# A change to a kernel

A Trainium2 kernel in raw Bass. Each change is traced through the code before it is run; then its result is given, and at the end why.

## The inputs

From the reference program:

~~~python
kernel_name = 'mk_decoder_preln_d4_seqx_r8_66ca7a'
~~~

The reference program's inputs, by name, type and shape:

~~~text
x: float32 [1, 1024, 128]
ctx_1024: float32 [1, 6404, 128]
mask_SxS_bc0: bool [1024, 1024]
mask_BxSxS2_if1: int32 [1, 1024, 6404]
mask_BxS2_bk0: bool [1, 6404]
mask_BxS2_if0: int32 [1, 6404]
L0_attn_Wq: float32 [128, 128]
L0_attn_Wk: float32 [32, 128]
L0_attn_Wv: float32 [32, 128]
L0_attn_Wp: float32 [128, 128]
L0_attn_q_gain: float32 [16]
L0_xattn_Wq: float32 [128, 128]
L0_xattn_Wk: float32 [128, 128]
L0_xattn_Wv: float32 [128, 128]
L0_xattn_hist_W: float32 [128, 256]
L0_xattn_hist_b: float32 [256]
L0_xattn_hist_ln_g: float32 [256]
L0_xattn_hist_ln_b: float32 [256]
L0_xattn_ctx_W1: float32 [256, 64]
L0_xattn_ctx_b1: float32 [64]
L0_xattn_ctx_W2: float32 [64, 1]
L0_xattn_ctx_b2: float32 [1]
L0_xattn_kg_W1: float32 [256, 128]
L0_xattn_kg_b1: float32 [128]
L0_xattn_kg_ln_g: float32 [128]
L0_xattn_kg_ln_b: float32 [128]
L0_xattn_kg_W2: float32 [128, 144]
L0_xattn_kg_b2: float32 [144]
L0_xattn_proj_W: float32 [128, 128]
L0_xattn_proj_b: float32 [128]
L0_ffn_Wg: float32 [128, 8]
L0_ffn_W1: float32 [8, 128, 256]
L0_ffn_W2: float32 [8, 256, 128]
L1_attn_time_decay: float32 [128]
L1_attn_time_first: float32 [128]
L1_attn_time_mix_k: float32 [1, 1, 128]
L1_attn_time_mix_v: float32 [1, 1, 128]
L1_attn_time_mix_r: float32 [1, 1, 128]
L1_attn_W_key: float32 [128, 128]
L1_attn_W_value: float32 [128, 128]
L1_attn_W_receptance: float32 [128, 128]
L1_attn_W_output: float32 [128, 128]
L1_xattn_Wq: float32 [128, 128]
L1_xattn_Wk: float32 [128, 128]
L1_xattn_Wv: float32 [128, 128]
L1_xattn_Wo: float32 [128, 128]
L1_xattn_bo: float32 [128]
L1_ffn_W1: float32 [128, 512]
L1_ffn_b1: float32 [512]
L1_ffn_W2: float32 [512, 128]
L1_ffn_b2: float32 [128]
L2_attn_w_qkv: float32 [384, 128]
L2_attn_w_out: float32 [128, 128]
L2_attn_b_out: float32 [128]
L2_attn_proj: float32 [8, 16, 128]
L2_xattn_q_w: float32 [128, 128]
L2_xattn_q_b: float32 [128]
L2_xattn_kv_w: float32 [128, 256]
L2_xattn_kv_b: float32 [256]
L2_xattn_proj_w: float32 [128, 128]
L2_xattn_proj_b: float32 [128]
L2_ffn_gate_w: bfloat16 [32, 128]
L2_ffn_bias: float32 [32]
L2_ffn_W1: bfloat16 [32, 128, 64]
L2_ffn_W3: bfloat16 [32, 128, 64]
L2_ffn_W2: bfloat16 [32, 64, 128]
L2_ffn_sw1: bfloat16 [64, 128]
L2_ffn_sw3: bfloat16 [64, 128]
L2_ffn_sw2: bfloat16 [128, 64]
L3_attn_Wq: float32 [4, 128, 128]
L3_attn_Wk: float32 [4, 128, 128]
L3_attn_Wv: float32 [4, 128, 128]
L3_attn_Wg: float32 [4, 128, 128]
L3_attn_Wo: float32 [4, 128, 128]
L3_attn_W1: float32 [4, 128, 256]
L3_attn_W2: float32 [4, 256, 128]
L3_attn_ln_scale: float32 [128]
L3_attn_ln_bias: float32 [128]
L3_attn_gn_scale: float32 [4, 128]
L3_attn_gn_bias: float32 [4, 128]
L3_xattn_Wk: float32 [128, 128]
L3_xattn_bk: float32 [128]
L3_xattn_Wv: float32 [128, 128]
L3_xattn_bv: float32 [128]
L3_xattn_Wq: float32 [128, 128]
L3_xattn_bq: float32 [128]
L3_xattn_Woff: float32 [80, 128]
L3_xattn_boff: float32 [80]
L3_xattn_Wo: float32 [128, 128]
L3_xattn_bo: float32 [128]
L3_ffn_W1: float32 [8, 128, 512]
L3_ffn_b1: float32 [8, 512]
L3_ffn_W2: float32 [8, 512, 128]
L3_ffn_b2: float32 [8, 128]
~~~

## The kernel

This version passes the check below. Parts that the changes do not touch are left out, as marked.

~~~python
from contextlib import ExitStack
import concourse.bass as bass
from concourse import mybir
P = 128
T = 1024
NT = T // P
D = 128
H = 16
HD = D // H
S = 6404
KT = (S + P - 1) // P
SP = KT * P
BANK = 512
NBANK = 8
# ... lines 15 to 25 left out
class InOrder:
    def __init__(self, eng, sem, base=0):
        self.eng, self.sem, self.base, self.n = eng, sem, base, 0
    def step(self, ins):
        ins.then_inc(self.sem, 1)
        self.n += 1
        self.eng.wait_ge(self.sem, self.base + self.n)
# ... lines 33 to 42 left out
    def sb(self, name, shape, dt=F32):
        return self.ctx.enter_context(self.nc.sbuf_tensor(self.unique(name), shape, dt))
    def sem(self, name):
        sem = self.nc.alloc_semaphore(self.unique(name))
        Stage.used.append(sem)
        return sem
# ... lines 49 to 58 left out
def bc(ap, shape):
    while ap.ndim < len(shape):
        ap = ap.unsqueeze(ap.ndim)
    return ap.to_broadcast(list(shape))
# ... lines 63 to 68 left out
    def sb(self, name, shape, dt=F32):
# ... lines 70 to 75 left out
def setup(k, need):
# ... lines 77 to 81 left out
    with Stage(nc) as s:
# ... lines 83 to 99 left out
        def _(sp):
# ... lines 101 to 103 left out
            for i, (n, r) in enumerate(sw):
                dst = wb_rows[0:r, wide[n], :] if n in wide else w_rows[0:r, i, :]
                sp.dma_start(dst, dr[n]).then_inc(loaded, 16)
# ... lines 107 to 111 left out
        def _(dve):
# ... lines 113 to 122 left out
            for i, (src, dst, r) in enumerate(pieces):
                dve.wait_ge(turned, i + 1)
                nc.vector.tensor_copy(dst, k.ps[0:src.shape[1], i % NBANK, 0:r]).then_inc(kept, 1)
        @block.tensor
        def _(pe):
# ... lines 128 to 130 left out
            for i, (src, dst, r) in enumerate(pieces):
                if i >= NBANK:
                    pe.wait_ge(kept, i - NBANK + 1)
                nc.tensor.transpose(k.ps[0:src.shape[1], i % NBANK, 0:r], src, k.ident[0:r, 0:r]).then_inc(turned, 1)
# ... lines 135 to 182 left out
def load(k, pairs):
    nc = k.nc
    with Stage(nc) as t:
# ... lines 186 to 188 left out
        def _(sp):
            with nc.allow_non_contiguous_dma("a few small vectors lie by partition"):
                for dst, src in pairs:
                    sp.dma_start(dst, src).then_inc(loaded, 16)
            sp.wait_ge(loaded, 16 * len(pairs))
def row(k, name, n, at=0):
    return k.dram[name][at:at + n].partition_broadcast(P)
def project(k, srcT, tiles, w, n, dst, bias=None, act=None):
# ... lines 197 to 199 left out
    with Stage(nc) as s:
# ... lines 201 to 213 left out
        def _(dve):
            for g, ts in enumerate(groups):
                dve.wait_ge(product, g + 1)
                src = k.ps[:, g % NBANK, 0:len(ts) * n].rearrange("p (t n) -> p t n", n=n)
                out = dst[:, ts[0]:ts[0] + len(ts), :]
                if bias is None:
                    nc.vector.tensor_copy(out, src).then_inc(kept, 1)
                else:
                    nc.vector.tensor_tensor(out, src, mid(bias, len(ts)), ALU.add).then_inc(kept, 1)
# ... lines 223 to 239 left out
def project_add(k, srcT, w, bias=None):
    nc = k.nc
    with Stage(nc) as s:
# ... lines 243 to 254 left out
        def _(dve):
            o = InOrder(dve, order)
            for b in range(2):
                part = k.x[:, 4 * b:4 * b + 4, :]
# ... lines 259 to 341 left out
def hash_ffn(k):
# ... lines 343 to 346 left out
    with Stage(nc) as s:
# ... lines 348 to 356 left out
        with Stage(nc) as g:
# ... lines 358 to 365 left out
            def _(dve):
# ... lines 367 to 381 left out
                o.step(nc.vector.tensor_tensor(eq[:], mid(k.iota[:, 0:E], NT), bc(a[:], [P, NT, E]), ALU.is_equal))
# ... lines 383 to 386 left out
def floor(o, nc, out, a, tmp):
    o.step(nc.vector.tensor_scalar(out[:], a[:], ROUND, -ROUND, ALU.add, ALU.add))
    o.step(nc.vector.tensor_tensor(tmp[:], out[:], a[:], ALU.is_gt))
    o.step(nc.vector.tensor_tensor(out[:], out[:], tmp[:], ALU.subtract))
def choice_ffn(k):
# ... lines 392 to 396 left out
    with Stage(nc) as s:
# ... lines 398 to 404 left out
        with Stage(nc) as g:
# ... lines 406 to 440 left out
            def _(dve):
                o = InOrder(dve, order)
# ... lines 443 to 445 left out
                nc.vector.tensor_tensor(cand[:], lg, bc(red[:], [P, NT, E]), ALU.subtract).then_inc(shifted, 1)
# ... lines 447 to 449 left out
                nc.vector.tensor_tensor(probs[:], probs[:], bc(red[:], [P, NT, E]), ALU.mult).then_inc(probs_ready, 1)
# ... lines 451 to 460 left out
                o.step(nc.vector.tensor_tensor(sel[:], sel[:], bc(red[:], [P, NT, E]), ALU.max))
# ... lines 462 to 465 left out
                o.step(nc.vector.tensor_tensor(cand[:], cand[:], bc(red[:], [P, NT, E]), ALU.is_equal))
# ... lines 467 to 469 left out
                o.step(nc.vector.tensor_tensor(cand[:], cand[:], bc(red[:], [P, NT, E]), ALU.is_equal))
# ... lines 471 to 479 left out
def time_mix_average(k, mixed):
    nc, dr = k.nc, k.dram
    with Stage(nc) as s:
# ... lines 483 to 487 left out
        rest = s.sb("rest", [P, 3])
# ... lines 489 to 529 left out
        def _(dve):
            o = InOrder(dve, order)
# ... lines 532 to 536 left out
            o.step(nc.vector.tensor_scalar(rest[:], col[:, 2:5], -1.0, 1.0, ALU.mult, ALU.add))
            for i in range(3):
                o.step(nc.vector.tensor_scalar(mixed[:, i, :], hs[:, 0:T], rest[:, i:i + 1], None, ALU.mult))
# ... lines 540 to 550 left out
            o.step(nc.vector.scalar_tensor_tensor(out=keep[:], in0=m[:, 0:T], scalar=decay[:, 1:2], in1=m[:, 1:T + 1],
                                                  op0=ALU.add, op1=ALU.subtract))
            nc.vector.tensor_tensor(new[:], kk, m[:, 1:T + 1], ALU.subtract).then_inc(to_power, 1)
            o.step(nc.vector.tensor_scalar(uk[:], kk, col[:, 1:2], None, ALU.add))
            o.step(nc.vector.tensor_tensor(top[:], uk[:], m[:, 0:T], ALU.max))
            o.step(nc.vector.tensor_tensor(c1[:], m[:, 0:T], top[:], ALU.subtract))
            nc.vector.tensor_tensor(c2[:], uk[:], top[:], ALU.subtract).then_inc(to_power, 1)
# ... lines 558 to 571 left out
def linear_attention(k):
# ... lines 573 to 575 left out
    with Stage(nc) as s:
# ... lines 577 to 611 left out
        with Stage(nc) as g:
# ... lines 613 to 622 left out
            scores = g.sem("scores")
            prod_ready = g.sem("prod_ready")
            sums = g.sem("sums")
# ... lines 626 to 628 left out
            def _(pe):
                for h in range(HH):
# ... lines 631 to 644 left out
                    last.then_inc(scores, 1)
# ... lines 646 to 651 left out
                    last.then_inc(sums, 1)
# ... lines 653 to 658 left out
            def _(dve):
                o = InOrder(dve, order)
                o.step(nc.vector.memset(v1[:], 1.0))
                o.step(nc.vector.tensor_copy(v1[:, :, :, 0:HW], v[:].rearrange("p t (h d) -> p t h d", h=HH)))
                for h in range(HH):
# ... lines 664 to 667 left out
                    if h >= 1:
                        dve.wait_ge(scores, h)
                    nc.vector.scalar_tensor_tensor(out=feat[:], in0=both, scalar=0.0, in1=low[:],
                                                   op0=ALU.max, op1=ALU.add).then_inc(feat_ready, 1)
                    dve.wait_ge(scores, h + 1)
                    if h >= 1:
                        dve.wait_ge(sums, h)
# ... lines 675 to 681 left out
                    dve.wait_ge(sums, h + 1)
# ... lines 683 to 685 left out
                    nc.vector.tensor_tensor(out[:, :, h * HW:(h + 1) * HW], acc[:, :, 0:HW], bc(z[:], [P, NT, HW]),
# ... lines 687 to 728 left out
def retention_layer(k, i, table, within, powers_in, blocks, head_of):
    nc, dr = k.nc, k.dram
    HH, HW = 8, 16
    with Stage(nc) as s:
# ... lines 733 to 743 left out
        with Stage(nc) as g:
# ... lines 745 to 757 left out
            scores = g.sem("scores")
            prod_ready = g.sem("prod_ready")
            sums = g.sem("sums")
# ... lines 761 to 767 left out
            def _(dve):
                o = InOrder(dve, order)
                cos, sin = (table[:, a].unsqueeze(2).to_broadcast([P, NT, HH, 8]) for a in range(2))
                for j in range(2):
                    src = qkvg[:, :, j * D:(j + 1) * D]
                    x1, x2 = half(src, 0), half(src, 1)
                    o.step(nc.vector.tensor_tensor(four(t1), x1, cos, ALU.mult))
                    o.step(nc.vector.tensor_tensor(four(t2), x2, sin, ALU.mult))
                    o.step(nc.vector.tensor_tensor(half(rot[:, j], 0), four(t1), four(t2), ALU.subtract if j == 0 else ALU.add))
# ... lines 777 to 780 left out
                    else:
                        o.step(nc.vector.tensor_tensor(half(rot[:, j], 1), four(t2), four(t1), ALU.subtract))
# ... lines 783 to 803 left out
                for t in range(NT):
                    dve.wait_ge(scores, t + 1)
                    if t >= 2:
                        dve.wait_ge(sums, t - 1)
                    nc.vector.tensor_tensor(prod[:, t % 2], k.ps[:, 2 * (t % 2):2 * (t % 2) + 2, :].rearrange("p a (h n) -> p (a h) n", n=P),
                                            within[:], ALU.mult).then_inc(prod_ready, 1)
                for b in range(2):
                    dve.wait_ge(sums, 4 * b + 4)
# ... lines 812 to 814 left out
            def _(pe):
# ... lines 816 to 826 left out
                def weigh(t):
# ... lines 828 to 832 left out
                    last.then_inc(scores, 1)
                def add_up(t):
# ... lines 835 to 842 left out
                    last.then_inc(sums, 1)
# ... lines 844 to 848 left out
        with Stage(nc) as g:
# ... lines 850 to 865 left out
            def _(dve):
                o = InOrder(dve, order)
                o.step(nc.vector.tensor_reduce(red[:], y, AX.X, ALU.add))
                o.step(nc.vector.tensor_scalar(red[:], red[:], 1.0 / HW, None, ALU.mult))
                o.step(nc.vector.tensor_tensor(y, y, bc(red[:], [P, NT * HH, HW]), ALU.subtract))
# ... lines 871 to 875 left out
                o.step(nc.vector.tensor_tensor(y, y, bc(red[:], [P, NT * HH, HW]), ALU.mult))
# ... lines 877 to 883 left out
def routed_ffn(k):
# ... lines 885 to 887 left out
    PAIRS = E // 2
    normalise(k)
    with Stage(nc) as s:
        gateT = s.sb("gateT", [E, T])
        spread = s.sb("spread", [E, PAIRS, P])
        wa = s.sb("wa", [P, E, F])
        wb = s.sb("wb", [P, E, F])
        wc = s.sb("wc", [P, PAIRS, D])
        with Stage(nc) as g:
            raw = g.sb("raw", [P, 3, E * F], BF16)
            before = g.sb("before", [P, P])
            bias = g.sb("bias", [P, E])
            load(k, [(raw[:, 0, :].rearrange("p (e f) -> p e f", e=E), dr["L2_ffn_W1"].rearrange("e d f -> d e f")),
                     (raw[:, 1, :].rearrange("p (e f) -> p e f", e=E), dr["L2_ffn_W3"].rearrange("e d f -> d e f")),
                     (raw[:, 2, :].rearrange("p (e d) -> p e d", d=D), dr["L2_ffn_W2"].rearrange("(q b) i d -> (b i) q d", b=2)),
                     (before[:], dr["c_before"]), (bias[:], row(k, "L2_ffn_bias", E)), (spread[:], dr["c_spread"])])
            scores = g.sb("scores", [P, NT, E])
            keys = g.sb("keys", [P, NT, E])
# ... lines 906 to 926 left out
            def _(pe):
# ... lines 928 to 932 left out
                nc.tensor.matmul(k.ps[:, 1, 0:NT * E], before[:], sel[:].rearrange("p t e -> p (t e)"), start=True,
# ... lines 934 to 944 left out
            def _(act):
                act.wait_ge(logits, 1)
                nc.scalar.activation(scores[:].rearrange("p t e -> p (t e)"), k.ps[:, 0, 0:NT * E], ACT.Sigmoid).then_inc(sig, 1)
            @block.vector
            def _(dve):
                o = InOrder(dve, order)
                dve.wait_ge(sig, 1)
                o.step(nc.vector.tensor_tensor(keys[:], scores[:], mid(bias[:], NT), ALU.add))
                for t in range(NT):
                    o.step(nc.vector.max(top8[:, t, :], keys[:, t, :]))
                    o.step(nc.vector.max_index(place[:, t, :], top8[:, t, :], keys[:, t, :]))
                o.step(nc.vector.tensor_copy(placef[:], place[:]))
                for j in range(TOP):
                    dst = sel if j == 0 else eq
                    o.step(nc.vector.tensor_tensor(dst[:], mid(k.iota[:, 0:E], NT), bc(placef[:, :, j], [P, NT, E]), ALU.is_equal))
# ... lines 960 to 965 left out
                o.step(nc.vector.tensor_tensor(scores[:], scores[:], sel[:], ALU.mult))
                o.step(nc.vector.tensor_reduce(red[:], scores[:], AX.X, ALU.add))
                o.step(nc.vector.tensor_scalar(red[:], red[:], 1e-12, None, ALU.max))
                o.step(nc.vector.reciprocal(red[:], red[:]))
                o.step(nc.vector.tensor_tensor(scores[:], scores[:], bc(red[:], [P, NT, E]), ALU.mult))
                dve.wait_ge(counts, 1)
                o.step(nc.vector.tensor_scalar(eq[:].rearrange("p t e -> p (t e)"), k.ps[:, 1, 0:NT * E], float(PLACES), None, ALU.is_lt))
                nc.vector.tensor_tensor(sel[:], scores[:], eq[:], ALU.mult).then_inc(gate_ready, 1)
                dve.wait_ge(turned, 1)
                o.step(nc.vector.tensor_copy(gateT[:], k.ps[0:E, 2:4, :].rearrange("p a b -> p (a b)")))
        with Stage(nc) as g:
# ... lines 977 to 987 left out
            def _(pe):
                def up_products(q):
                    if q >= 1:
                        pe.wait_ge(hid_ready, q)
                    m = P if q < PAIRS else F
                    for b in range(2):
                        ht = k.hT[:, b * BANK:(b + 1) * BANK]
                        a1 = wa[:, 2 * q:2 * q + 2, :] if q < PAIRS else k.wT["L2_ffn_sw1"][:]
                        a3 = wb[:, 2 * q:2 * q + 2, :] if q < PAIRS else k.wT["L2_ffn_sw3"][:]
                        nc.tensor.matmul(k.ps[0:m, b, :], a1, ht, start=True, stop=True)
                        last = nc.tensor.matmul(k.ps[0:m, 2 + b, :], a3, ht, start=True, stop=True)
                        if q < PAIRS:
                            last = nc.tensor.matmul(k.ps[:, 4 + b, :], spread[:, q, :], gateT[:, b * BANK:(b + 1) * BANK],
                                                    start=True, stop=True)
                    last.then_inc(up, 1)
                def down_product(q):
                    pe.wait_ge(hid_ready, q + 1)
                    for t in range(NT):
                        m = P if q < PAIRS else F
                        w = wc[:, q, :] if q < PAIRS else k.wT["L2_ffn_sw2"][:]
                        last = nc.tensor.matmul(k.ps[:, 6 + t // 4, (t % 4) * P:(t % 4 + 1) * P],
                                                hid[0:m, q % 2, t * P:(t + 1) * P], w, start=(q == 0 and t % 4 == 0), stop=(q == PAIRS),
                                                skip_group_check=True)
                    last.then_inc(used, 1)
                for q in range(PAIRS + 1):
# ... lines 1013 to 1015 left out
                down_product(PAIRS)
            @block.scalar
            def _(act):
                for q in range(PAIRS + 1):
                    m = P if q < PAIRS else F
# ... lines 1021 to 1025 left out
            def _(dve):
                for q in range(PAIRS + 1):
                    m = P if q < PAIRS else F
# ... lines 1029 to 1033 left out
                    if q < PAIRS:
# ... lines 1035 to 1038 left out
                o = InOrder(dve, order)
                for b in range(2):
                    part = k.x[:, 4 * b:4 * b + 4, :]
                    dve.wait_ge(used, PAIRS + 1)
                    o.step(nc.vector.tensor_tensor(part, part, k.ps[:, 6 + b, :].rearrange("p (t d) -> p t d", d=D), ALU.add))
PARTS = 6
ONE = PARTS * HD
SHIFT = ONE + 1
ROWS = SHIFT + 3
SLOT = 64
LOW8 = -57344.0
LOWER = 2.0 ** 14
BYTE8 = 251.0
STEP8 = 2.0 ** -8
PAIRS = H // 2
def attend(k, tiles, q, keys, values, out, key_mask=None, mask8=None):
    nc = k.nc
    n_keys = tiles * P
    kgroups = [range(a, min(a + 8, tiles)) for a in range(0, tiles, 8)]
    chunks = [(a, min(a + BANK, n_keys)) for a in range(0, n_keys, BANK)]
    NC, NG = len(chunks), len(kgroups)
# ... lines 1060 to 1070 stand in the diff
            for p in range(1, PAIRS):
                phase(p, p % 2)
            return
        with eng.Fori(0, PAIRS // 2 - 1) as i:
            phase(2 * i + 1, 1)
            phase(2 * i + 2, 0)
        phase(PAIRS - 1, 1)
    with Stage(nc) as s:
        kstack = s.sb("kstack", [P, tiles, 2, SLOT], BF16)
        qstack = s.sb("qstack", [P, 2, NT, 2, SLOT], BF16)
        kturned = s.sb("kturned", [P, 2, n_keys], BF16)
        qturned = s.sb("qturned", [P, 2, T], BF16)
        vstack = s.sb("vstack", [P, 2, tiles, 2, HD + 1])
        left = s.sb("left", [P, max(tiles, NT), 2, HD])
        probs = s.sb("probs", [P, 4, T])
        maxima = s.sb("maxima", [P, 2 * NT, NC])
        shift = s.sb("shift", [P, 2 * NT])
        shift_left = s.sb("shift_left", [P, 2 * NT])
        empty = s.sb("empty", [P, 2, 2 * NT])
        sums = s.sb("sums", [P, BANK])
# ... lines 1091 to 1096 stand in the diff
        ring_filled = s.sem("ring_filled")
        ring_free = s.sem("ring_free")
        dve_order = s.sem("dve_order")
        shift_ready = s.sem("shift_ready")
        scores_filled = s.sem("scores_filled")
        probs_ready = s.sem("probs_ready")
        unit_done = s.sem("unit_done")
        sums_taken = s.sem("sums_taken")
        block = s.block()
        def ring(j):
# ... lines 1107 to 1168 stand in the diff
                bank = ring(j)
                pe.wait_ge(ring_free, base + max(j - 2, 0)) if not (isinstance(base, int) and base + max(j - 2, 0) == 0) else None
                turned = k.ps[:, bank, :].bitcast(BF16)
                if item[0] == "keys":
                    if item[1] == 0:
                        pe.wait_ge(stacks_ready, pp + 1)
                    for m, t in enumerate(kgroups[item[1]]):
                        last = nc.tensor.transpose(turned[:, m * P:(m + 1) * P],
                                                   kstack[:, t].rearrange("p a r -> p (a r)"), k.ident16[:])
                elif item[0] == "queries":
                    if item[1] == 1:
                        pe.wait_ge(shift_ready, pp + 1)
                    for t in range(NT):
                        last = nc.tensor.transpose(turned[:, t * P:(t + 1) * P],
                                                   qstack[:, par, t].rearrange("p a r -> p (a r)"), k.ident16[:])
                elif item[0] == "chunk":
                    _, a, t, c = item
                    if (a, t, c) == (0, 0, 0):
                        pe.wait_ge(ring_free, base + j)
                    lo, hi = chunks[c]
                    rows = slice(a * SLOT, a * SLOT + SHIFT)
                    last = nc.tensor.matmul(k.ps[:, bank, 0:hi - lo], qturned[rows, par, t * P:(t + 1) * P],
                                            kturned[rows, par, lo:hi], start=True, stop=True)
                else:
                    pe.wait_ge(sums_taken, 4 * (pp + 1))
                    for m in range(4):
                        last = nc.tensor.transpose(k.ps[:, bank, m * P:(m + 1) * P], sums[:, m * P:(m + 1) * P], k.ident[:])
                last.then_inc(ring_filled, 1)
            def scores(p, par, n):
                t, a = divmod(n, 2)
                if n >= 2 or not (isinstance(p, int) and p == 0):
                    pe.wait_ge(probs_ready, 2 * tiles * p + n - 1)
                rows = slice(a * SLOT, a * SLOT + ROWS)
                for b in range(2):
                    last = nc.tensor.matmul(k.ps[:, 2 * (n % 2) + b, :], kturned[rows, par, t * P:(t + 1) * P],
                                            qturned[rows, par, b * BANK:(b + 1) * BANK], start=True,
                                            stop=(mask8 is None), skip_group_check=True)
                    if mask8 is not None:
                        for m in range(4):
                            last = nc.tensor.matmul(k.ps[:, 2 * (n % 2) + b, m * P:(m + 1) * P],
                                                    mask8[:, 4 * b + m, t * P:(t + 1) * P], k.lower[:],
                                                    start=False, stop=True, skip_group_check=True)
                last.then_inc(scores_filled, 1)
            def weigh(p, par, t):
                if t == 0:
                    pe.wait_ge(values_ready, p + 1)
                    if not (isinstance(p, int) and p == 0):
                        pe.wait_ge(sums_taken, 4 * p)
                pe.wait_ge(probs_ready, 2 * tiles * p + 2 * t + 2)
                for a in range(2):
                    for b in range(2):
                        at = 32 * (2 * a + b)
                        last = nc.tensor.matmul(k.ps[at:at + HD + 1, 4, :], vstack[:, par, t, a, :],
                                                probs[:, (2 * tiles * par + 2 * t + a) % 4, b * BANK:(b + 1) * BANK],
                                                start=(t == 0), stop=(t == tiles - 1), skip_group_check=True)
                last.then_inc(unit_done, 1)
            for j, item in enumerate(prepare):
# ... lines 1226 to 1248 stand in the diff
        def _(act):
            def phase(p, par):
                first = isinstance(p, int) and p == 0
                for n in range(2 * tiles):
                    act.wait_ge(scores_filled, 2 * tiles * p + n + 1)
                    if n >= 4 or not first:
                        act.wait_ge(unit_done, tiles * p + n // 2 - 1)
                    nc.scalar.activation(probs[:, (2 * tiles * par + n) % 4, :], score_buffer(n), ACT.Exp,
# ... lines 1257 to 1263 stand in the diff
        @block.vector
        def _(dve):
            def ring_item(o, item, pp, par, base, j):
                bank = ring(j)
                dve.wait_ge(ring_filled, base + j + 1)
                turned = k.ps[:, bank, :].bitcast(BF16)
                if item[0] == "keys":
                    ts = kgroups[item[1]]
                    last = nc.vector.tensor_copy(kturned[:, par, ts[0] * P:(ts[-1] + 1) * P], turned[:, 0:len(ts) * P])
                elif item[0] == "queries":
                    last = nc.vector.tensor_copy(qturned[:, par, :], turned)
                elif item[0] == "chunk":
                    _, a, t, c = item
                    lo, hi = chunks[c]
                    dst = maxima[:, a * NT + t, c:c + 1]
                    if mask8 is None:
                        last = nc.vector.tensor_reduce(dst, k.ps[:, bank, 0:hi - lo], AX.X, ALU.max)
                    else:
                        if j >= 4:
                            dve.wait_ge(ring_free, base + j - 3)
                        last = nc.vector.tensor_tensor_reduce(junk[:, j % 4, 0:hi - lo], k.ps[:, bank, 0:hi - lo],
                                                              mask8[:, t, lo:hi].bitcast(mybir.dt.uint8), 1.0, -3.0e38,
                                                              ALU.subtract, ALU.max, dst)
                else:
                    acc = k.ps[:, bank, :].rearrange("p (m a b r) -> p a b m r", m=4, a=2, b=2)
                    inv = inverse[:].rearrange("p (a b m) -> p a b m", a=2, b=2)
                    o.step(nc.vector.reciprocal(inv, acc[:, :, :, :, HD]))
                    for a in range(2):
                        last = nc.vector.tensor_tensor(out[:, :, bass.ds(16 * pp + 8 * a, 8)].rearrange("p (b m) d -> p b m d", b=2),
                                                       acc[:, a, :, :, 0:HD], bc(inv[:, a], [P, 2, 4, HD]), ALU.mult)
                        if a == 0:
                            o.step(last)
                last.then_inc(ring_free, 1)
                if item == prepare[-2]:
                    dve.wait_ge(ring_free, base + j + 1)
                    place_shift(o, par)
            def place_shift(o, par):
                o.step(nc.vector.tensor_reduce(shift[:], maxima[:], AX.X, ALU.max, negate=True))
                if mask8 is not None:
                    o.step(nc.vector.tensor_scalar(empty[:, 0], shift[:], BYTE8 / 2, None, ALU.is_gt))
                    o.step(nc.vector.tensor_scalar(empty[:, 1], empty[:, 0], -1.0, 1.0, ALU.mult, ALU.add))
                    o.step(nc.vector.tensor_tensor(shift[:], shift[:], empty[:, 1], ALU.mult))
                    o.step(nc.vector.scalar_tensor_tensor(out=shift[:], in0=empty[:, 0], scalar=-LOW8 * LOWER, in1=shift[:],
                                                          op0=ALU.mult, op1=ALU.add))
                parts = [qstack[:, par, :, :, SHIFT + i].rearrange("p t a -> p a t") for i in range(3)]
                whole = shift[:].rearrange("p (a t) -> p a t", a=2)
                rest = shift_left[:].rearrange("p (a t) -> p a t", a=2)
                o.step(nc.vector.tensor_copy(parts[0], whole))
                o.step(nc.vector.tensor_tensor(rest, whole, parts[0], ALU.subtract))
# ... lines 1313 to 1318 stand in the diff
                ring_item(o, item, 0, 0, 0, j)
            assert o.n == PREP, o.n
# ... lines 1321 to 1330 stand in the diff
            p = PAIRS - 1
            ring_item(InOrder(dve, dve_order, before(p, PREP, 2) + 2), ("sums",), p, 1, before(p, G, 1) + 1, 0)
def context_turned(k, s):
    nc = k.nc
    ctxT = s.sb("ctxT", [P, SP])
    full, rest = S // P, S % P
    groups = [range(a, min(a + 4, KT)) for a in range(0, KT, 4)]
    with Stage(nc) as g:
        rows = g.sb("rows", [P, KT, D])
        loaded = [g.sem(f"loaded{i}") for i in range(5)]
        zeroed = g.sem("zeroed")
        turned = g.sem("turned")
        kept = g.sem("kept")
        block = g.block()
        cuts = [0, 16, 32, full]
        @block.sync
        def _(sp):
            sp.wait_ge(zeroed, 1)
            sp.dma_start(rows[0:rest, full, :], k.dram["ctx_1024"][0, full * P:S]).then_inc(loaded[3], 16)
            for i in range(3):
# ... lines 1351 to 1389 left out
def masked_attention(k):
    nc, dr = k.nc, k.dram
    normalise(k)
    with Stage(nc) as s:
# ... lines 1394 to 1420 left out
        keys = s.sb("keys", [P, KT, D])
        values = s.sb("values", [P, KT, D])
        with Stage(nc) as g:
            ctxT = context_turned(k, g)
            project(k, ctxT, KT, k.wT["L1_xattn_Wk"][:], D, keys)
            project(k, ctxT, KT, k.wT["L1_xattn_Wv"][:], D, values)
        attend(k, KT, q, keys, values, out, ends[:], mask8)
        turn(k, out, outT)
        project_add(k, outT, k.wT["L1_xattn_Wo"][:], bo[:])
def cross_attention(k):
    nc, dr = k.nc, k.dram
    normalise(k)
    with Stage(nc) as s:
# ... lines 1434 to 1441 left out
        full, rest = S // P, S % P
# ... lines 1443 to 1447 left out
        load(k, [(maskb[:, 0:full], dr["mask_BxS2_bk0"][0, 0:full * P].rearrange("(t p) -> p t", p=P)),
                 (maskb[0:rest, full:full + 1], dr["mask_BxS2_bk0"][0, full * P:S].rearrange("(p a) -> p a", a=1))])
# ... lines 1450 to 1458 left out
        keys = s.sb("keys", [P, KT, D])
        values = s.sb("values", [P, KT, D])
        with Stage(nc) as g:
            ctxT = context_turned(k, g)
            project(k, ctxT, KT, wkv[:, 0:D], D, keys, bias[:, 1, :])
            project(k, ctxT, KT, wkv[:, D:2 * D], D, values, bias[:, 2, :])
        attend(k, KT, q, keys, values, out, ends[:])
        turn(k, out, k.hT)
        project_add(k, k.hT, wo[:], bias[:, 3, :])
def quantise(k, src, dstT, scale):
    nc = k.nc
    with Stage(nc) as s:
# ... lines 1471 to 1478 left out
        def _(dve):
            o = InOrder(dve, order)
            o.step(nc.vector.tensor_reduce(scale[:], src[:], AX.X, ALU.max, apply_absolute_value=True))
            o.step(nc.vector.tensor_scalar(scale[:], scale[:], 1e-8, 1.0 / 127.0, ALU.max, ALU.mult))
            o.step(nc.vector.reciprocal(inv[:], scale[:]))
            o.step(nc.vector.tensor_tensor(whole[:], src[:], bc(inv[:], [P, NT, D]), ALU.mult))
# ... lines 1485 to 1496 left out
def ternary_attention(k):
    nc, dr = k.nc, k.dram
    KVH = 4
    KVD = KVH * HD
# ... lines 1501 to 1503 left out
    with Stage(nc) as s:
# ... lines 1505 to 1512 left out
        keys = s.sb("keys", [P, NT, D])
        values = s.sb("values", [P, NT, D])
        out = s.sb("out", [P, NT, D])
        with Stage(nc) as g:
            rows = g.sb("rows", [P, 4, D])
            later = g.sb("later", [P, P])
# ... lines 1519 to 1523 left out
            spread = g.sem("spread")
# ... lines 1525 to 1529 left out
            def _(sp):
# ... lines 1531 to 1534 left out
                sp.dma_start(later[:], dr["c_before"]).then_inc(loaded, 16)
            @block.vector
            def _(dve):
                o = InOrder(dve, order)
# ... lines 1539 to 1541 left out
                for t in range(NT):
                    if t:
                        o.step(nc.vector.memset(bytes8[:, t, 0:t * P], 0))
                    o.step(nc.vector.tensor_scalar(bytes8[:, t, t * P:(t + 1) * P], later[:], BYTE8, None, ALU.mult))
# ... lines 1546 to 1552 left out
                dve.wait_ge(spread, 1)
# ... lines 1554 to 1567 left out
            def _(pe):
                pe.wait_ge(summed, 1)
                nc.tensor.matmul(k.ps[:, 0, 0:4], k.ones[:], total[:], start=True, stop=True).then_inc(spread, 1)
                pe.wait_ge(rounded, 1)
                at = 0
                for i, (n, r) in enumerate(names):
                    last = nc.tensor.transpose(k.ps[:, 1, at:at + r], rows[0:r, i, :], k.ident[0:r, 0:r])
                    at += r
                last.then_inc(turned, 1)
        quantise(k, k.h, intT, scale)
        with Stage(nc) as g:
# ... lines 1579 to 1600 left out
            def _(dve):
                o = InOrder(dve, order)
                dve.wait_ge(product, 1)
                acc = k.ps[:, 0:4, :].rearrange("p b (j n) -> p (b j) n", j=2)
                o.step(nc.vector.tensor_tensor(q[:], acc[:, :, 0:D], bc(scale[:], [P, NT, D]), ALU.mult))
                o.step(nc.vector.tensor_tensor(small[:], acc[:, :, D:N], bc(scale[:], [P, NT, 2 * KVD]), ALU.mult))
                o.step(nc.vector.tensor_scalar(q[:], q[:], alpha[:, 0:1], None, ALU.mult))
                for i in range(2):
                    part = small[:, :, i * KVD:(i + 1) * KVD]
                    o.step(nc.vector.tensor_scalar(part, part, alpha[:, 1 + i:2 + i], None, ALU.mult))
# ... lines 1611 to 1619 left out
                for src, heads, at, fac in ((q[:], H, 0, var[:, :, 0:H]), (kk, KVH, D, var[:, :, H:H + KVH])):
                    src4 = src.rearrange("p t (h d) -> p t h d", d=HD)
                    dst4 = turn1[:, :, at:at + heads * HD].rearrange("p t (h d) -> p t h d", d=HD)
# ... lines 1623 to 1631 left out
                    o.step(nc.vector.tensor_tensor(dst4[:, :, :, half:HD], u2, u1, ALU.subtract))
# ... lines 1633 to 1635 left out
                for h in range(KVH):
                    for dst, src in ((keys, turn1[:, :, D + h * HD:D + (h + 1) * HD]),
                                     (values, small[:, :, KVD + h * HD:KVD + (h + 1) * HD])):
                        o.step(nc.vector.tensor_copy(dst[:, :, h * rep * HD:(h + 1) * rep * HD].rearrange("p t (r d) -> p t r d", d=HD),
                                                     src.unsqueeze(2).to_broadcast([P, NT, rep, HD])))
        attend(k, NT, q, keys, values, out, None, mask8)
        quantise(k, out, intT, scale)
        with Stage(nc) as g:
# ... lines 1644 to 1653 left out
            def _(dve):
                o = InOrder(dve, order)
                dve.wait_ge(product, 1)
                acc = k.ps[:, 0:2, :].rearrange("p b (j n) -> p (b j) n", j=4)
                o.step(nc.vector.tensor_tensor(out[:], acc, bc(scale[:], [P, NT, D]), ALU.mult))
                o.step(nc.vector.tensor_scalar(out[:], out[:], alpha[:, 3:4], None, ALU.mult))
                o.step(nc.vector.tensor_tensor(k.x[:], k.x[:], out[:], ALU.add))
def context_kernels(k, kern):
# ... lines 1662 to 1664 left out
    with Stage(nc) as s:
# ... lines 1666 to 1688 left out
        with Stage(nc) as g:
# ... lines 1690 to 1700 left out
            def _(dve):
                o = InOrder(dve, order)
                o.step(nc.vector.tensor_reduce(red[:], eh[:], AX.X, ALU.add))
                o.step(nc.vector.tensor_scalar(red[:], red[:], 1.0 / C, None, ALU.mult))
                nc.vector.tensor_tensor(eh[:], eh[:], bc(red[:], full), ALU.subtract).then_inc(centred, 1)
# ... lines 1706 to 1710 left out
                o.step(nc.vector.tensor_tensor(eh[:], eh[:], bc(red[:], full), ALU.mult))
# ... lines 1712 to 1722 left out
        with Stage(nc) as g:
# ... lines 1724 to 1760 left out
            def _(dve):
# ... lines 1762 to 1764 left out
                o = InOrder(dve, order)
# ... lines 1766 to 1768 left out
        with Stage(nc) as g:
# ... lines 1770 to 1787 left out
            def _(dve):
                o = InOrder(dve, order)
# ... lines 1790 to 1803 left out
                o.step(nc.vector.tensor_scalar(z[:], z[:], st[:, 1:2], None, ALU.subtract))
# ... lines 1805 to 1818 left out
                nc.vector.tensor_tensor(by_head, by_head, bc(red[:], [1, H, 9]), ALU.subtract).then_inc(to_act, 1)
# ... lines 1820 to 1822 left out
                nc.vector.tensor_tensor(by_head, by_head, bc(red[:], [1, H, 9]), ALU.mult).then_inc(to_pe, 1)
# ... lines 1824 to 1933 left out
def planes(k, qz, kT, v, kern, shifts, head8, keep, lose, out, WIN, NW):
    nc = k.nc
    with Stage(nc) as s:
# ... lines 1937 to 1943 left out
        cleared = s.sem("cleared")
# ... lines 1945 to 1947 left out
        scores = s.sem("scores")
# ... lines 1949 to 1955 left out
        sums = s.sem("sums")
# ... lines 1957 to 1962 left out
        def heads(eng, head, straight=False):
# ... lines 1964 to 1969 left out
            with eng.Fori(1, H // 2 - 1) as i:
# ... lines 1971 to 1974 left out
        def back(h, w, n):
            return (w - n) % NW, -1 if w < n else 0, not (isinstance(h, int) and h == 0 and w < n)
        @block.tensor
        def _(pe):
            def score(h, par, w, u):
# ... lines 1980 to 1982 left out
                if not (isinstance(u, int) and u == 0):
# ... lines 1984 to 1987 left out
                last.then_inc(scores, 1)
            def mix(par, w, u):
                nr, no = rows(w)
                pe.wait_ge(masked, u + 1)
                if not (isinstance(u, int) and u == 0):
# ... lines 1993 to 1999 left out
            def turn_powers(w, u):
                nr, no = rows(w)
                pe.wait_ge(powers, u + 1)
                if not (isinstance(u, int) and u == 0):
# ... lines 2004 to 2008 left out
            def weigh(h, w, u):
# ... lines 2010 to 2016 left out
                last.then_inc(sums, 1)
# ... lines 2018 to 2048 left out
        def _(dve):
            def prepare(h, par):
# ... lines 2051 to 2073 left out
            def keep_turned(w, u):
                nr, no = rows(w)
                dve.wait_ge(turned, u + 1)
                if not (isinstance(u, int) and u < 3):
                    dve.wait_ge(sums, u - 2)
                nc.vector.tensor_copy(powerT[:, w % 3, :, 0:no], two(4).rearrange("p (t n) -> p t n", n=P)[:, :, 0:no]).then_inc(turned_kept, 1)
            def finish(h, w, u):
                nr, no = rows(w)
                dve.wait_ge(sums, u + 1)
# ... lines 2083 to 2086 left out
            nc.vector.memset(plane[:, :, 0:1], 0.0).then_inc(cleared, 1)
            nc.vector.memset(plane[:, :, T + 1:T + 2], 0.0).then_inc(cleared, 1)
            dve.wait_ge(cleared, 2)
            prepare(0, 0)
            def head(h, par):
                for w in range(NW):
                    u = h * NW + w
                    nr, no = rows(w)
                    dve.wait_ge(scores, u + 1)
# ... lines 2096 to 2116 left out
def deformable_attention(k):
# ... lines 2118 to 2124 left out
    with Stage(nc) as s:
# ... lines 2126 to 2130 left out
        with Stage(nc) as g:
# ... lines 2132 to 2150 left out
            with Stage(nc) as f:
# ... lines 2152 to 2165 left out
                def _(dve):
                    both = bias[:].rearrange("p c (h d) -> p h c d", h=H)
                    for t in range(KT):
# ... lines 2169 to 2171 left out
                        for nb in range(2):
                            src = k.ps[:, 2 * (t % 4) + nb, 0:2 * D].rearrange("p (c h d) -> p h c d", c=2, h=H)
                            nc.vector.tensor_tensor(lines[:, t % 3, :, nb], src, both, ALU.add).then_inc(line_ready, 1)
                @block.sync
                def _(sp):
# ... lines 2177 to 2183 left out
                    def part(r, a):
                        return table[r:r + 1, :].rearrange("p (h a r) -> p h a r", h=H, a=2)[:, :, a, :]
                    for dst, src in ((table[0:1, :], zero[:]), (table[S + 2:S + 3, :], zero[:]), (part(1, 0), half), (part(S + 1, 1), half)):
                        sp.dma_start(dst, src).then_inc(stored[0], 16)
                    sp.wait_ge(stored[0], 16 * ((KT + 2) // 3 + 4))
        with Stage(nc) as g:
# ... lines 2190 to 2199 left out
            full, rest = S // P, S % P
# ... lines 2201 to 2207 left out
            with Stage(nc) as f:
# ... lines 2209 to 2212 left out
                spread = f.sem("spread")
                block = f.block()
                @block.tensor
                def _(pe):
                    pe.wait_ge(counted, 1)
                    nc.tensor.matmul(k.ps[:, 0, 0:1], k.ones[:], few[:, 0:1], start=True, stop=True).then_inc(spread, 1)
                @block.vector
                def _(dve):
# ... lines 2221 to 2223 left out
                    dve.wait_ge(spread, 1)
# ... lines 2225 to 2247 left out
def sampled_attention(k, qp, index, frac, table, NK, LINE):
# ... lines 2249 to 2251 left out
    with Stage(nc) as s:
# ... lines 2253 to 2266 left out
        def _(pool):
            for t in range(NT):
                if t >= 2:
                    pool.wait_ge(used, t - 1)
                for j in range(HK):
                    nc.gpsimd.indirect_dma_start(line[:, t % 2, j, :], None, lines_of,
                                                 bass.IndirectOffsetOnAxis(ap=index[:, t, j:j + 1], axis=0)).then_inc(gathered[t % 2], 16)
# ... lines 2274 to 2279 left out
        def _(dve):
            o = InOrder(dve, order)
            by_head = score[:].rearrange("p (h j) -> p h j", h=H)
            for t in range(NT):
# ... lines 2284 to 2286 left out
                nc.vector.tensor_tensor(far[:], line[:, t % 2, :, 2 * HD:LINE], bc(frac[:, 1, t, :], full), ALU.mult).then_inc(used, 1)
# ... lines 2288 to 2295 left out
                nc.vector.tensor_tensor(by_head, by_head, bc(red[:], [P, H, NK]), ALU.subtract).then_inc(shifted, 1)
# ... lines 2297 to 2381 left out
~~~

## The check

Each version is built for the chip and then run in the instruction-level simulator with its race detector on. The run must end, and the outputs must be finite and agree with the reference within bounds. A version can fail by a data race, a semaphore race, a deadlock, NaN or inf, wrong values, a read of memory that it has not written, or a refusal by the build. The simulator fills memory that was never written with NaN and refuses most reads of bytes that still belong to an earlier tile. The race detector takes semaphore waits and drains, with what follows from them, as order. Queue order serves between TensorE's matmuls and transposes, except in the row-tile case below; on another engine it does not order a compute instruction's write after an earlier compute instruction's read, whatever the distance. It also counts as data races, when nothing orders them, two engines on one PSUM bank and 32-partition quadrant, reads included; two matmuls from different row tiles of one tiling mode into one bank and quadrant; and two Pool instructions in which different Q7 cores both read or both write the same 16 partitions, the cores being counted from each operand's start partition. A wait on an engine's compute instruction covers its earlier compute instructions. Most reads of SBUF or PSUM bytes last written under another tensor's name are refused, padding included.

## Change 1, to the kernel above

~~~diff
--- before.py
+++ after.py
@@ -1060,11 +1060,18 @@
     prepare = ([("keys", g) for g in range(NG)] + [("queries", 0)] +
                [("chunk", a, t, c) for a in range(2) for t in range(NT) for c in range(NC)] + [("queries", 1)])
     G = len(prepare)
+    FILL = 3 * (tiles - (4 if tiles > 2 * NT else 1))
     STEPS = 6 + (4 if mask8 is not None else 0)
     def before(p, a, b):
         if isinstance(p, int) and p == 0:
             return a
         return 2 * a + (p - 1) * (a + b)
+    def items_of(p, par):
+        first, last = isinstance(p, int) and p == 0, isinstance(p, int) and p == PAIRS - 1
+        items = [] if last else [(item, p + 1, 1 - par) for item in prepare]
+        return items if first else items[:NG] + [(("sums",), p - 1, 1 - par)] + items[NG:]
+    def sums_place(p):
+        return 0 if isinstance(p, int) and p == PAIRS - 1 else NG
     def phases(eng, phase, straight=False):
         phase(0, 0)
         if straight:
@@ -1091,6 +1098,7 @@
         inverse = s.sb("inverse", [P, 2 * NT])
         junk = s.sb("junk", [P, 4, BANK], BF16)
         cleared = s.sem("cleared")
+        first_order = s.sem("first_order")
         pool_order = s.sem("pool_order")
         stacks_ready = s.sem("stacks_ready")
         values_ready = s.sem("values_ready")
@@ -1107,62 +1115,47 @@
             return 5 + j % 3
         def score_buffer(n):
             return k.ps[:, 2 * (n % 2):2 * (n % 2) + 2, :].rearrange("p a b -> p (a b)")
+        N_CLEAR = 6 + (key_mask is not None)
+        def split(e, o, src, stack, first, second, third, last_step=None):
+            rest = left[:, 0:src.shape[1]]
+            def slot(i):
+                return stack[:, :, :, i * HD:(i + 1) * HD]
+            o.step(e.tensor_copy(slot(first[0]), src))
+            o.step(e.tensor_tensor(rest, src, slot(first[0]), ALU.subtract))
+            o.step(e.tensor_copy(slot(second[0]), rest))
+            o.step(e.tensor_tensor(rest, rest, slot(second[0]), ALU.subtract))
+            o.step(e.tensor_copy(slot(third[0]), rest))
+            copies = [(slot(i), slot(part[0])) for part in (first, second, third) for i in part[1:]]
+            for dst, src2 in copies[:-1]:
+                o.step(e.tensor_copy(dst, src2))
+            return copies[-1]
+        per_pair = 2 * 8 - 1
+        def stacks(eng, e, o, pp, par):
+            src = keys[:, :, 16 * pp:16 * pp + 16].rearrange("p t (a d) -> p t a d", a=2)
+            dst, last = split(e, o, src, kstack, (0, 1, 2), (3, 4), (5,))
+            o.step(e.tensor_copy(dst, last))
+            src = q[:, :, 16 * pp:16 * pp + 16].rearrange("p t (a d) -> p t a d", a=2)
+            dst, last = split(e, o, src, qstack[:, par], (0, 3, 5), (1, 4), (2,))
+            e.tensor_copy(dst, last).then_inc(stacks_ready, 1)
+            eng.wait_ge(stacks_ready, pp + 1)
         @block.gpsimd
         def _(pool):
-            nc.gpsimd.memset(kstack[:], 0.0).then_inc(cleared, 1)
-            nc.gpsimd.memset(qstack[:], 0.0).then_inc(cleared, 1)
-            nc.gpsimd.memset(vstack[:], 1.0).then_inc(cleared, 1)
-            nc.gpsimd.memset(sums[:], 0.0).then_inc(cleared, 1)
-            pool.wait_ge(cleared, 4)
-            nc.gpsimd.memset(kstack[:, :, :, SHIFT:ROWS], 1.0).then_inc(cleared, 1)
-            nc.gpsimd.memset(qstack[:, :, :, :, ONE:ONE + 1], 1.0).then_inc(cleared, 1)
-            n_clear = 6
-            if key_mask is not None:
-                nc.gpsimd.tensor_copy(kstack[:, :, :, ONE], bc(key_mask, [P, tiles, 2])).then_inc(cleared, 1)
-                n_clear = 7
-            pool.wait_ge(cleared, n_clear)
-            def split(o, src, stack, first, second, third, last_step=None):
-                rest = left[:, 0:src.shape[1]]
-                def slot(i):
-                    return stack[:, :, :, i * HD:(i + 1) * HD]
-                o.step(nc.gpsimd.tensor_copy(slot(first[0]), src))
-                o.step(nc.gpsimd.tensor_tensor(rest, src, slot(first[0]), ALU.subtract))
-                o.step(nc.gpsimd.tensor_copy(slot(second[0]), rest))
-                o.step(nc.gpsimd.tensor_tensor(rest, rest, slot(second[0]), ALU.subtract))
-                o.step(nc.gpsimd.tensor_copy(slot(third[0]), rest))
-                copies = [(slot(i), slot(part[0])) for part in (first, second, third) for i in part[1:]]
-                for dst, src2 in copies[:-1]:
-                    o.step(nc.gpsimd.tensor_copy(dst, src2))
-                return copies[-1]
-            per_pair = 2 * 8 - 1
-            def stacks(pp, par):
-                o = InOrder(pool, pool_order, pp * per_pair)
-                src = keys[:, :, bass.ds(16 * pp, 16)].rearrange("p t (a d) -> p t a d", a=2)
-                dst, last = split(o, src, kstack, (0, 1, 2), (3, 4), (5,))
-                o.step(nc.gpsimd.tensor_copy(dst, last))
-                src = q[:, :, bass.ds(16 * pp, 16)].rearrange("p t (a d) -> p t a d", a=2)
-                dst, last = split(o, src, qstack[:, par], (0, 3, 5), (1, 4), (2,))
-                nc.gpsimd.tensor_copy(dst, last).then_inc(stacks_ready, 1)
-                pool.wait_ge(stacks_ready, pp + 1)
+            pool.wait_ge(cleared, N_CLEAR)
             def value_stack(pp, par):
-                src = values[:, :, bass.ds(16 * pp, 16)].rearrange("p t (a d) -> p t a d", a=2)
+                src = values[:, :, 16 * pp:16 * pp + 16].rearrange("p t (a d) -> p t a d", a=2)
                 nc.gpsimd.tensor_copy(vstack[:, par, :, :, 0:HD], src).then_inc(values_ready, 1)
+            def stacks_of(pp):
+                stacks(pool, nc.gpsimd, InOrder(pool, pool_order, (pp - 1) * per_pair), pp, pp % 2)
             value_stack(0, 0)
-            stacks(0, 0)
             value_stack(1, 1)
             pool.wait_ge(ring_filled, NG)
-            stacks(1, 1)
-            pool.wait_ge(unit_done, tiles)
-            value_stack(2, 0)
-            pool.wait_ge(ring_filled, G + NG)
-            stacks(2, 0)
-            def later(pp, par):
-                pool.wait_ge(ring_filled, before(pp - 2, G, 1) + 1 + NG)
-                stacks(pp, par)
+            pool.wait_ge(stacks_ready, 1)
+            stacks_of(1)
+            for pp in range(2, PAIRS):
+                pool.wait_ge(ring_filled, before(pp - 2, G, 1) + NG)
+                stacks_of(pp)
                 pool.wait_ge(unit_done, (pp - 1) * tiles)
-                value_stack(pp, par)
-            for pp in range(3, PAIRS):
-                later(pp, pp % 2)
+                value_stack(pp, pp % 2)
         @block.tensor
         def _(pe):
             def ring_item(item, pp, par, base, j):
@@ -1226,23 +1219,36 @@
                 ring_item(item, 0, 0, 0, j)
             def phase(p, par):
                 base = before(p, G, 1)
-                alone = isinstance(p, int)
-                items = [] if alone and p == 0 else [(("sums",), p - 1, 1 - par)]
-                if not (alone and p == PAIRS - 1):
-                    items += [(item, p + 1, 1 - par) for item in prepare]
-                pe.wait_ge(ring_free, base)
-                scores(p, par, 0)
-                scores(p, par, 1)
-                at = 0
-                for t in range(tiles):
-                    upto = len(items) * (t + 1) // tiles
+                items = items_of(p, par)
+                last_phase = isinstance(p, int) and p == PAIRS - 1
+                spread = items if last_phase else items[:-1]
+                at, third = 0, 0
+                def some_items():
+                    nonlocal at, third
+                    third += 1
+                    upto = min(len(spread), -(-len(spread) * third // FILL))
                     for j in range(at, upto):
                         ring_item(items[j][0], items[j][1], items[j][2], base, j)
                     at = upto
-                    if t + 1 < tiles:
+                for t in range(tiles):
+                    more = t + 1 < tiles
+                    some_items()
+                    if more:
                         scores(p, par, 2 * t + 2)
+                    some_items()
+                    if more:
                         scores(p, par, 2 * t + 3)
+                    some_items()
+                    if t == tiles - 2 and not last_phase:
+                        ring_item(items[-1][0], items[-1][1], items[-1][2], base, len(items) - 1)
+                    if not more and not last_phase:
+                        pe.wait_ge(ring_free, base + len(items))
+                        scores(p + 1, 1 - par, 0)
+                        scores(p + 1, 1 - par, 1)
                     weigh(p, par, t)
+            pe.wait_ge(ring_free, G)
+            scores(0, 0, 0)
+            scores(0, 0, 1)
             phases(pe, phase)
             ring_item(("sums",), PAIRS - 1, 1, before(PAIRS - 1, G, 1) + 1, 0)
         @block.scalar
@@ -1257,7 +1263,7 @@
                                          scale=(1.0 if mask8 is None else 1.0 / STEP8)).then_inc(probs_ready, 1)
                 act.wait_ge(unit_done, tiles * (p + 1))
                 if not first:
-                    act.wait_ge(ring_filled, before(p, G, 1) + 1)
+                    act.wait_ge(ring_filled, before(p, G, 1) + sums_place(p) + 1)
                 for j in range(4):
                     nc.scalar.copy(sums[32 * j:32 * j + HD + 1, :], k.ps[32 * j:32 * j + HD + 1, 4, :]).then_inc(sums_taken, 1)
             phases(act, phase)
@@ -1313,6 +1319,17 @@
                 o.step(nc.vector.tensor_copy(parts[1], rest))
                 o.step(nc.vector.tensor_tensor(rest, rest, parts[1], ALU.subtract))
                 nc.vector.tensor_copy(parts[2], rest).then_inc(shift_ready, 1)
+            nc.vector.memset(kstack[:], 0.0).then_inc(cleared, 1)
+            nc.vector.memset(qstack[:], 0.0).then_inc(cleared, 1)
+            nc.vector.memset(vstack[:], 1.0).then_inc(cleared, 1)
+            nc.vector.memset(sums[:], 0.0).then_inc(cleared, 1)
+            dve.wait_ge(cleared, 4)
+            nc.vector.memset(kstack[:, :, :, SHIFT:ROWS], 1.0).then_inc(cleared, 1)
+            nc.vector.memset(qstack[:, :, :, :, ONE:ONE + 1], 1.0).then_inc(cleared, 1)
+            if key_mask is not None:
+                nc.vector.tensor_copy(kstack[:, :, :, ONE], bc(key_mask, [P, tiles, 2])).then_inc(cleared, 1)
+            dve.wait_ge(cleared, N_CLEAR)
+            stacks(dve, nc.vector, InOrder(dve, first_order), 0, 0)
             PREP = STEPS - 1
             o = InOrder(dve, dve_order)
             for j, item in enumerate(prepare):
@@ -1321,10 +1338,7 @@
             def phase(p, par):
                 base = before(p, G, 1)
                 o = InOrder(dve, dve_order, before(p, PREP, 2))
-                alone = isinstance(p, int)
-                items = [] if alone and p == 0 else [(("sums",), p - 1, 1 - par)]
-                if not (alone and p == PAIRS - 1):
-                    items += [(item, p + 1, 1 - par) for item in prepare]
+                items = items_of(p, par)
                 for j, (item, pp, pr) in enumerate(items):
                     ring_item(o, item, pp, pr, base, j)
             phases(dve, phase, mask8 is not None)
~~~

### Trace

1. The diff, hunk by hunk.
   - `FILL`, `items_of` and `sums_place` are new. The `sums` item moves from index 0 to index `NG` in the middle phases.
   - A semaphore `first_order` is added.
   - `split` and `stacks` become generic over the engine. Pool loses its memsets and pair 0's stacks. It waits on `cleared`, `ring_filled`, `stacks_ready` and `unit_done`.
   - On PE, ring items are spread over thirds of a step. `scores(p + 1, .., 0/1)` are issued before the last `weigh` of phase p. Banks 0-3 hold scores, 4 the accumulators, 5-7 the ring.
   - ACT's wait before it overwrites `sums` uses `sums_place(p)`.
   - DVE gains the memsets of `kstack`, `qstack`, `vstack`, `sums`, the mask copy and pair 0's stacks. Its phases use `items_of`.

2. Constants. `S = 6404` gives tiles 51, NG 7, NC 13, G = 7+1+208+1 = 217. The ternary call has tiles 8, NG 1, NC 2, G = 1+1+32+1 = 35. `PAIRS` is 8. Phases are 0, then 1..6 (looped or straight), then 7.

3. Item counts and bases. Phase 0 has G items, phases 1..6 have G+1, and phase 7 has `[] + [sums] + []` = 1. `before(p, G, 1)` gives G, 2G, 3G+1, ..., which matches. The trailing `sums` uses `before(7) + 1`. For symbolic p, `first` and `last` are both False, right for 1..6. PE and DVE call the same `items_of`, so index j, bank `5 + j % 3` and base agree. Closed.

4. Are all items issued exactly once on PE? With tiles 8, FILL = 21. A middle phase has 36 items and `spread` 35. The first third gives ceil(35/21) = 2 (keys, sums). At t = 6 the third call makes `third` = 21, so `upto` = 35, and then `items[-1]` goes out at index 35. With tiles 51, FILL = 141, passed at t = 46; `items[-1]` goes at t = 49. Phase 7: ceil(1/FILL) = 1, so `sums` goes at t = 0. Closed by `min(len(spread), ...)`.

5. Ring bank reuse across phases. Was the removed `pe.wait_ge(ring_free, base)` needed? Items j = 0, 1, 2 each wait `base + max(j - 2, 0)` = base, so the whole earlier phase is drained. Item j waits for j-3. In phase 0 base is G, not 0, so the wait is emitted. The first chunk waits `base + j`: for tiles 8 in phase 1 that is j = 3, covering keys, sums and queries. Closed.

6. Early scores. `scores(p + 1, 1 - par, 0)` reads `kturned[.., 1-par]` and `qturned[.., 1-par]`. `pe.wait_ge(ring_free, base + len(items))` requires all copies, the shifted queries included. Banks 0-1 were last read by activation n = 2·tiles-2, and the wait is `probs_ready >= 2*tiles*(p+1) - 1`, exactly that one. `scores(.., 1)` waits for `2*tiles*(p+1)`, the last activation, before banks 2-3. For p = 0 the argument is 1, so the wait is not skipped. Parity a still equals n % 2, so each score bank keeps its row tile. Closed.

7. Could those waits deadlock, since `weigh(p, tiles-1)` comes after them? The last activation, n = 2·tiles-1, waits `unit_done >= tiles*p + tiles - 2`, and weigh(tiles-3) satisfies it. The shifted queries wait on `shift_ready`, from DVE, whose items wait only on `ring_filled` and its own semaphores. All those items are already issued. No cycle.

8. Probs slots. Activation 0 of phase p+1 now has its scores early. ACT still first passes `act.wait_ge(unit_done, tiles * (p + 1))` and the four copies, so it cannot overwrite probs that the last weigh reads. Closed.

9. `sums`. ACT in phase p ≥ 1 waits `ring_filled >= base + NG + 1`, the transposes at index NG; in phase 7 it waits base + 1, index 0. PE's `sums` item waits `sums_taken >= 4p`, which ACT gives after `unit_done >= tiles*p`. That last weigh of p-1 precedes it on PE. ACT's own wait in p-1 is on an item already issued. Bank 4 stays guarded by `pe.wait_ge(sums_taken, 4 * p)` at t = 0. Closed both ways.

10. `kturned[.., 1-par]` is overwritten by DVE in phase p while pair p-1's scores read it? DVE waits `ring_filled >= base + 1`, a PE instruction after every score of phase p-1, and a wait on it covers them. The early scores for phase p read `par`, the other half. Closed.

11. DVE side. `o` starts at `before(p, PREP, 2)`, and its total per middle phase does not depend on where `sums` sits: PREP + 2. `junk[j % 4]` waits for `j - 3` from j = 4. For smaller j, the previous phase's `dve.wait_ge(ring_free, base + j + 1)` before `place_shift` covers earlier uses. Closed.

12. Single `kstack`. Pool writes pair pp after `ring_filled >= before(pp - 2, G, 1) + NG`. Pair pp-1's keys are indices 0..NG-1 of phase pp-2, with nothing in front of them now, so dropping the old +1 is exact. For pp = 1 the wait is NG from the prologue. `qstack[:, pp % 2]` was last transposed in phase pp-3, earlier on PE. Closed.

13. Shared `left` and `stacks_ready`. DVE does pair 0 through 15 `first_order` steps (8 + 7) and then `stacks_ready` 1. Pool passes `pool.wait_ge(stacks_ready, 1)` before touching `left` and before its own increments. Each value therefore has one source, and DVE's wait for 1 cannot be met by Pool. Pool's base is `(pp - 1) * 15`, from 0. No semaphore race here.

14. Clears. All `cleared` increments are DVE's: 4, then 2 or 3, and `N_CLEAR` is 6 or 7. DVE waits 4 before overwriting the SHIFT and ONE columns. Pool waits `N_CLEAR` before `vstack`. PE gets `kstack` and `qstack` through `stacks_ready`, `vstack` through `values_ready`. ACT writes `sums` after `unit_done`, which follows from those. No unwritten bytes are read.

15. Are two back-to-back value stacks on Pool ordered? They write different halves of `vstack` from the same start partition, so no two cores share 16 partitions. PE's wait for `values_ready` 1 needs the first; completions on one engine cover earlier ones. `value_stack(pp)` waits `unit_done >= (pp-1)*tiles`, the end of phase pp-2, the last reader of that half. Its place after `stacks_of(pp)` blocks nothing: phase pp-1's keys need only `stacks_of(pp)`, already done. Closed.

16. Legality. The moved operations are memset, copy and subtract between SBUF tensors starting at partition 0, so both inputs share a quadrant, as the Trainium skill's VectorE page wants. The copies between slots do not overlap in bytes. The five-index ONE memset collapses to one stride of 64. No SBUF tensor is added, only one semaphore; how `Stage` recycles semaphores is left out. `key_mask`, `keys` and `q` are now read on DVE; the stage boundary that orders their writers is also left out.

17. Weighing. Every moved wait matches its new index. The riskiest access is the early `scores(p + 1, ..)` into banks 0-3 from freshly turned halves, closed by `pe.wait_ge(ring_free, base + len(items))` with the `probs_ready` wait in `scores`. The remaining doubt lies in unseen stage code and semaphore supply. The version is expected to pass.

Verdict before the run: it passes the check (chance of passing: 88 in 100).

### Result

The version passed the check.

## Why change 1 passed

A near version deadlocked:

~~~text
DeadlockException: Deadlock detected!
simulate(): machine quiescent with 21 timeline(s) still parked — deadlock:
  core 0 I-1136: parked on SemWait { wait: SyncWait { sync_type: semaphore, id: 126, ant_name: Some("ring_free_1"), wait_mode: sem_ge_imm, wait_value: Some(67), wait_reg: None }, receive_overhead_ns: 12 }
  core 0 I-2314: parked on SemWait { wait: SyncWait { sync_type: semaphore, id: 131, ant_name: Some("unit_done_1"), wait_mode: sem_ge_imm, wait_value: Some(8), wait_reg: None }, receive_overhead_ns: 8 }
[cut]
~~~

From that version to this one:

~~~diff
--- before.py
+++ after.py
@@ -1061,5 +1061,5 @@
                [("chunk", a, t, c) for a in range(2) for t in range(NT) for c in range(NC)] + [("queries", 1)])
     G = len(prepare)
-    FILL = 3 * tiles if tiles <= 2 * NT else 3 * (tiles - 4)
+    FILL = 3 * (tiles - (4 if tiles > 2 * NT else 1))
     STEPS = 6 + (4 if mask8 is not None else 0)
     def before(p, a, b):
~~~

The place closest to breaking is the last ring item, which PE sends at `if t == tiles - 2` whatever `at` has reached. It needs all of `spread` issued before it.

`FILL = 3 * (tiles - (4 if tiles > 2 * NT else 1))` ensures this. With tiles 8 it gives 21. At t = 6 the third call has `third` = 21, so phase 0's 34 spread items are all out before index 34. With tiles 51, FILL is 141 and is reached at t = 46, before t = 49.

The near version differs only in that line, and has FILL 24 for tiles 8. At t = 6 it reaches ceil(34·21/24) = 30, yet sends item 34. Its wait is base + 34 - 2 = 35 + 32 = 67, the value in the message for `ring_free_1`. Only 35 + 30 = 65 items were issued, so DVE can never free 67, and items 30 to 33 stand behind PE's own wait. The parked `unit_done_1` >= 8 is then a consequence: PE never reaches the last weighs of phase 0. It is likely ACT's `tiles * (p + 1)` or Pool's `(pp - 1) * tiles`.

The rule comes from the code: an in-order PE stream must not wait on ring items that it issues later.

On a chip. No chip run of this version is shown, and a pass in the simulator leaves that open.

The trace in hindsight. The forecast was right. Step 4 decided it: its count at t = 6, `third` = 21 and `upto` = 35, then index 35, is the needed order, worked for a middle phase.

Step 4 is false in "Closed by `min(len(spread), ...)`". That cap only prevents overrun; the near version's diff leaves it alone, and it deadlocked. The order is kept by FILL being 21, no more than the 21 calls made by t = 6. Phase 0, where the near version stopped, was not counted. Step 7 relied on "already issued" without giving that count.

Step 16 and the last step rested on left-out `Stage` lines; the pass settles those doubts for this run.

To carry over. When work is spread over loop steps by a rounded quota and one final item is sent at a fixed step, compute the quota reached at that step for each tile count and phase length, and compare it with the count that the final item's wait demands.
